# Modulated transformer block with attention and routed experts over eight batches

A Trainium2 kernel in raw Bass, and a series of changes to it. Each change is traced through the code, then its result is given.

The kernel runs eight batches through modulated layer norms, sixteen-head attention with a subtracted row maximum, and a router with two shared and sixteen routed experts. `plan` places every step in slots of 30 units, and the engine loops shown each walk the same `PLAN` and act on the kinds that concern them. The PE writes scores, transposes and products into PSUM banks; the Vector engine empties the `V_KINDS` banks apart from a few handed to the Scalar engine, the Scalar engine empties the `R_KINDS` banks, and Pool makes the low halves of the split `F_KINDS` operands. Before the loops the engines build constants such as `ident_wide`, `pick`, `shift` and the two halves of `wide`. Explicit semaphores order everything: `made` and `taken` counts per kind, `RINGS` for bank reuse, and separate counters for setup and DMA loads.

## The inputs

The reference program's inputs, by name, type and shape:

~~~text
L0_attn_x: float32 [8, 512, 256]
L0_attn_wq: float32 [256, 256]
L0_attn_bq: float32 [256]
L0_attn_wk: float32 [256, 256]
L0_attn_bk: float32 [256]
L0_attn_wv: float32 [256, 256]
L0_attn_bv: float32 [256]
L0_attn_wo: float32 [256, 256]
L0_attn_bo: float32 [256]
L0_ffn_shared_up: float32 [2, 128, 256]
L0_ffn_shared_down: float32 [2, 256, 128]
L0_ffn_routed_up: float32 [16, 128, 256]
L0_ffn_routed_down: float32 [16, 256, 128]
L0_ffn_router_w: float32 [16, 256]
L0_c: float32 [8, 256]
L0_wmod: float32 [256, 1536]
~~~

## The kernel

This version passes the check below. Parts that the changes do not touch are left out, as marked.

~~~python
import concourse.bass as bass
from concourse import mybir
from contextlib import ExitStack
F32 = mybir.dt.float32
F16 = mybir.dt.float16
U32 = mybir.dt.uint32
I32 = mybir.dt.int32
ALU = mybir.AluOpType
ACT = mybir.ActivationFunctionType
AX = mybir.AxisListType
B, S, D = 8, 512, 256
H, DH = 16, 16
E, NSH, NEX = 128, 2, 18
NR, TOPK = NEX - NSH, 4
P = 128
TT = S // P
DC = D // P
G, GH = 4, 4
U = GH * TT
NGELU = 3
VW = DH + 1
NW, WL = 8, 2 * DC * NEX * E // 8
NST = 3
VROW = 2 * -(-(H * VW + P // 4 - VW) // 2)
EPS = 1e-5
SCALE = DH ** -0.5
MINGATE = 0.25
SETS = [0, 5, 10, 14, 18]
SETLEN = 5
NG = B * G
V_KINDS = ("max", "maxT", "oT", "wo", "v", "logit", "gateT")
R_KINDS = ("warm", "first", "exp", "onT", "h1T", "qk", "h2T", "up")
AUG = (16 * 14, 16 * 12)
SKIPPED = {"qk": 2}
F_KINDS = ("first", "onT", "h1T", "qk", "h2T")
NV, NRB = 3, 3
WARM = 2
PER = {"max": 64, "maxT": 4, "exp": 64, "oT": 4, "onT": 2, "wo": 2, "v": 2, "logit": 1, "gateT": 1,
       "h1T": 2, "first": 8, "qk": 4, "h2T": 2, "up": NEX, "pv": 16, "down": NEX * TT}
FIRST, LIGHT = -1, 6
BESIDE = {
# ... lines 42 to 48 left out
    ("logit", 0): (5, 11.2), ("top8", 0): (5, 13.2), ("idx8", 0): (5, 13.9), ("hit", 0): (5, 15.2), ("chosen", 0): (5, 16),
    ("e16", 0): (6, 0), ("esum", 0): (6, 1.2), ("einv", 0): (6, 1.9), ("gates", 0): (6, 3.2), ("gateT", 0): (6, 5.9),
    ("final", 0): (10, 16), ("final", 1): (10, 16.1), ("xg", 0): (3, 7.9),
    ("qk_out", 0): (-4, 16), ("qk_out", 1): (-3, 3.9), ("no_max", 0): (-3, 4.2), ("qk_in", 0): (-3, 5.2), ("qk_in", 1): (-3, 7.9),
    ("qk_out", 2): (-2, 0), ("qk_out", 3): (-2, 5.2), ("qk_in", 2): (-2, 6), ("qk_in", 3): (-2, 11.2),
    ("gates_out", 0): (6, 7.2), ("gates_in", 0): (6, 7.9), ("gates_in", 1): (6, 9.2), ("gates_in", 2): (7, 18), ("gates_in", 3): (8, 18),
    ("out", 0): (10, 17), ("out", 1): (10, 17.1), ("gb", 0): (8, 2.9), ("ga", 0): (2, 13.9), ("x_post", 0): (2, 17.5)}
MOVED = {("qk", 2, 1): (1, 6), ("qk", 3, 1): (1, 11), ("qk_out", 2, 1): (1, 7), ("qk_out", 3, 1): (1, 12),
         ("qk_in", 2, 1): (1, 14), ("qk_in", 3, 1): (1, 15)}
HEAD = [("x_pre", 0, 1), ("h1T", 0, 0), ("h1T", 1, 0), ("late", 0, 0), ("first", 0, 0), ("first", 1, 0), ("first", 2, 0), ("first", 3, 0)]
EARLY = {("first", 4): 4, ("first", 5): 5, ("first", 6): 8, ("first", 7): 9,
         ("qk", 2): 12, ("qk_out", 2): 12.1, ("qk", 3): 14, ("qk_out", 3): 14.1, ("qk_in", 2): 15, ("qk_in", 3): 16,
         ("v", 0): 18, ("v", 1): 19, ("wsplit", 0): 23, ("wsplit", 1): 24, ("wsplit", 2): 25, ("mods", 0): 26,
         ("stage", 3): 27, ("stage", 4): 28, ("stage", 5): 29}
SPLITS = [(0, 3), (0, 7), (0, 11), (2, 11), (3, 9)]
LEAD = {"first": (12, 2, 8), "light": (12, 2, 8), "full": (0, 0, 2)}
EVEN = [1 + 2 * k for k in range(8)]
FULL = {"max": EVEN, "exp": [k + .5 for k in EVEN], "down": [.5 + 3.2 * k for k in range(5)], "up": [16.5 + k for k in range(5)],
        "gated": [17.6, 18.6, 19.6, 20.6, 24.1], "hi": [17.61, 18.61, 19.61, 20.61, 24.11], "turn": [18], "early": [24, 26, 27, 28],
        "pv": [24.5, 25.5, 26.5, 27.5], "ahead": [25.4, 26.4, 27.4, 28.4], "oraw": [28.9]}
LIGHTLY = {**FULL, "max": [1, 3, 5, 7, 9, 11, 13, 15], "turn": [3]}
AFTER = {**FULL, "down": [1 + 4.4 * k for k in range(5)], "up": [3 + 4.4 * k for k in range(5)],
         "gated": [7.4 + 4.4 * k for k in range(5)], "hi": [7.41 + 4.4 * k for k in range(5)]}
OPENING = {**LIGHTLY, "early": [19, 20.5, 22, 23.5, 24.5, 25.5, 27, 28.5]}
TURN_BY_SCALAR = (0, 1)
PLACES = [dict(FULL), dict(FULL), dict(FULL), dict(FULL), LIGHTLY, AFTER, OPENING]
def by_scalar(item):
    kind, n, b = item
    return kind in ("maxT", "oraw") and b == 0 or kind == "maxT" and n in TURN_BY_SCALAR
def downs_before_final(n, b):
    return NEX * TT if n else NEX * TT - (2 if b < B - 1 else 2 * (NEX - SETS[3]))
def act_slot(b, c):
    return (NEX * b + c) % SETLEN
def group(kind, g):
    return [(kind, g % G * U + u, g // G) for u in range(U)] if 0 <= g < NG else []
def pairs(items):
    return [items[k:k + 2] for k in range(0, len(items), 2)]
def lead(g):
    return LEAD["first" if g == FIRST else "light" if g + 1 < LIGHT else "full"]
def slot(g, put):
    at = PLACES[6 if g == FIRST else 4 if g < LIGHT else 5 if g >= NG else g % G]
    before = lead(g - 1) if g > FIRST else (0, 0, 0)
    done, _, begun = before
    maxima, exps = pairs(group("max", g + 1)[done:]), pairs(group("exp", g)[begun:])
    ahead, early = pairs(group("max", g + 2)[:lead(g)[0]]), pairs(group("exp", g + 1)[:lead(g)[2]])
    turn = [("maxT", (g + 1) % G, (g + 1) // G)] if 0 <= g + 1 < NG else []
    ups = [(c, b) for b in range(B) for k in range(4) if 4 * b + 6 + k == g for c in range(SETS[k], SETS[k + 1])]
    downs = [(c, b) for b in range(B) for k in range(4) if 4 * b + 7 + k == g for c in range(SETS[k], SETS[k + 1])]
    if g < LIGHT:
        cut = len(ahead) - lead(g)[1] // 2
        for k, items in enumerate(maxima + [turn] * len(turn) + ahead[:cut]):
            put(at["max"][8 * k // (len(maxima) + len(turn) + cut)] + .01 * k, *items)
        ahead = ahead[cut:]
    else:
        for k, items in enumerate(maxima):
            put(at["max"][8 - len(maxima) + k], *items)
        put(at["turn"][0], *turn)
    for k, items in enumerate(exps):
        put(at["exp"][8 * k // len(exps)] + .01 * k, *items)
    for k, (c, b) in enumerate(downs):
        for t in range(TT):
            apart = 50 * (t // 2) if b == B - 1 and c >= SETS[3] else 0
            put(at["down"][k] + .8 * t + apart, ("down", TT * c + t, b))
    for k, (c, b) in enumerate(ups):
        put(at["up"][k], ("up", c, b))
        put(at["gated"][k], ("gated", c, b))
        put(at["hi"][k], ("act_hi", c, b))
    for k, items in enumerate(early):
        put(at["early"][k], *items)
    for k, items in enumerate(ahead):
        put(at["ahead"][k], *items)
    if 0 <= g < NG:
        for kc in range(TT):
            put(at["pv"][kc], ("pv", g % G * TT + kc, g // G))
        put(at["oraw"][0], ("oraw", g % G, g // G))
def plan():
    spots = []
    def put(g, place, *items):
        spots.extend((30 * g + place, len(spots) + k, item) for k, item in enumerate(items))
# ... lines 128 to 141 left out
PLAN = plan()
# ... lines 143 to 162 left out
def rings():
    banks, lent = {}, []
    for kinds, number in ((V_KINDS, NV), (R_KINDS, NRB)):
        found, last = ring(kinds, number, 1)
        banks.update(found)
        lent.append(last)
    return banks, lent, ring(F_KINDS, 2)[0]
RINGS, LAST_LENT, F_RING = rings()
def wait(eng, sem, per, b, k):
    value = b * per + k
    if isinstance(value, int) and value <= 0:
        return
    eng.wait_ge(sem, value)
def block_kernel(nc, x, c_t, wmod, wqkvo, bqk_in, bv, bo, w_up, w_down, router, out):
    q_d = nc.dram_tensor("q_parts", (2, DC, P, S), F16, kind="Internal").ap()
    k_d = nc.dram_tensor("k_parts", (2, DC, P, S), F16, kind="Internal").ap()
    gmod_d = nc.dram_tensor("gate_mods", (B, 2 * D), F32, kind="Internal").ap()
    gate_d = nc.dram_tensor("gates_by_expert", (NR, S), F32, kind="Internal").ap()
    ctx = ExitStack()
    with ctx:
        def sb(name, shape, dt=F32):
            return ctx.enter_context(nc.sbuf_tensor(name, shape, dt))
        def sem(name):
            return ctx.enter_context(nc.semaphore(name))
# ... lines 187 to 242 left out
        VB = [ctx.enter_context(nc.psum_tensor(f"vector_bank{n}", [P, S], F32)) for n in range(NV)]
        RB = [ctx.enter_context(nc.psum_tensor(f"scalar_bank{n}", [P, S], F32)) for n in range(NRB)]
        DB = [ctx.enter_context(nc.psum_tensor(f"down_bank{n}", [P, S], F32)) for n in range(2)]
        def heads_of(row):
            return row[:, 0:H * VW].rearrange("p (h w) -> p h w", h=H)[:, :, 1:VW]
        def four_times(row):
            return row.rearrange("p (h r d) -> p h r d", r=4, d=DH)
        def first_heads(weights):
            return weights[:, 0:P].rearrange("p (h d) -> p h d", d=DH).unsqueeze(2).broadcast_to([P, 8, 4, DH])
        def piece(parts, n):
            part = parts[n // (NW // 2)]
            flat = part[:].rearrange("p a n -> p (a n)")
            n = n % (NW // 2)
            return flat[:, WL * n:WL * (n + 1)]
# ... lines 257 to 272 left out
        made_lo = {"first": s_first, "onT": s_onlo, "h1T": s_h1lo, "qk": s_qklo, "h2T": s_h2lo}
        s_qkst, s_aug = [sem("q_stored"), sem("k_stored")], [sem("score_operands_loaded"), sem("score_operands_loaded2")]
        s_xg = sem("residual_plus_gated_bias")
        s_on = sem("normalised_steps")
        s_x2 = sem("attention_added")
        s_top, s_e16 = sem("router_steps"), sem("router_exp")
        s_gst, s_gld = sem("gates_stored"), [sem("gates0_loaded"), sem("gates1_loaded")]
        s_ehi, s_gated, s_elo = sem("expert_hi_made"), sem("expert_gated"), sem("expert_lo_made")
        s_fin, s_sum, s_out = sem("experts_times_gb"), sem("experts_added"), sem("out_stored")
        s_wide, s_rep = [sem("first_weights_hi"), sem("first_weights_lo")], sem("identity_spread")
        s_pick, s_pickT = sem("row_choices"), sem("biases_by_row")
        s_aug0, s_aug1 = sem("first_score_operand_constants"), sem("other_operand_constants")
        block = ctx.enter_context(nc.Block())
        def bank(item):
            return (RB + DB[1:] if item[0] in R_KINDS else VB + DB[:1])[RINGS[item][0]]
        def wait_taken(eng, user):
            if user:
                kind, n, b = user
                if kind == "setup":
                    eng.wait_ge(s_setup_v, 5)
                elif kind == "pv":
                    wait(eng, taken["pv"], G, b, n // TT + 1)
                elif kind != "warm":
                    wait(eng, taken[kind], PER[kind], b, n + 1 - SKIPPED.get(kind, 0))
        def wait_bank(eng, item):
            wait_taken(eng, RINGS[item][1])
        def wait_f(eng, item):
            if F_RING[item][1]:
                kind, n, b = F_RING[item][1]
                wait(eng, made_lo[kind], PER[kind], b, n + 1 - SKIPPED.get(kind, 0))
        @block.sync
        def _(sp):
            def stage(n):
                if n >= NST:
                    sp.wait_ge(s_wlo, n - NST + 1)
                src = w_up[P * (n // 2):P * (n // 2 + 1), WL * (n % 2):WL * (n % 2 + 1)] if n < NW // 2 else \
                    w_down[:, WL * (n - NW // 2):WL * (n - NW // 2 + 1)]
                sp.dma_start(w_st[:, n % NST, :], src).then_inc(s_wst[n % NST], 16)
            sp.dma_start(ct_st, c_t.rearrange("(c p) b -> p c b", c=DC)).then_inc(s_ct, 16)
            sp.dma_start(x_pre[:], x[0].rearrange("(t p) d -> p t d", t=TT)).then_inc(s_xpre, 16)
            mods = wmod.rearrange("(c p) n -> p c n", c=DC)
            sp.dma_start(wmod_st[:, :, 0:2 * D], mods[:, :, 0:2 * D]).then_inc(s_mod_in[0], 16)
            for m in range(2):
                sp.dma_start(w4_st[:, 4 * m:4 * m + 4, :],
                             wqkvo[2 * m:2 * m + 2].rearrange("w (c p) n -> p (w c) n", c=DC)).then_inc(s_w4[m], 16)
            sp.dma_start(bqk[:], bqk_in).then_inc(s_small, 16)
            sp.dma_start(bv_all[:], bv.partition_broadcast(P)).then_inc(s_small, 16)
            sp.dma_start(bo_all[:], bo.partition_broadcast(P)).then_inc(s_small, 16)
            sp.dma_start(wr_st, router.rearrange("(c p) n -> p c n", c=DC)).then_inc(s_small, 16)
            sp.dma_start(wmod_st[:, :, 2 * D:6 * D], mods[:, :, 2 * D:6 * D]).then_inc(s_mod_in[1], 16)
            for n in range(NST):
                stage(n)
            for kind, n, b in PLAN:
# ... lines 326 to 331 left out
                elif kind == "x_pre":
                    wait(sp, s_ln1, 12, b, 0)
                    sp.dma_start(x_pre[:], x[b].rearrange("(t p) d -> p t d", t=TT)).then_inc(s_xpre, 16)
                elif kind == "qk_out":
                    wait(sp, s_aug[n // 2], AUG[n // 2], b - 1 + n // 2, 0)
# ... lines 337 to 339 left out
                elif kind == "qk_in":
                    m, t = divmod(n, 2)
                    if n == (2 if b == 0 else 0) and b < 2:
                        sp.wait_ge(s_aug0, 2)
                        sp.wait_ge(s_aug1, 2 + 2 * TT)
                    wait(sp, s_qkst[t], 64, b, 32 * m)
                    wait(sp, made["exp"], 64, b - 1, 0)
                    wait(sp, made["max"], 64, b - 1, 0)
                    for odd in range(2):
                        for row, part in ((0, 0), (16, t == 0), (48, t)):
                            src = (q_d, k_d)[t][int(part), m].rearrange("(p two d) t -> two d p t", two=2, d=DH)[odd]
                            at = 64 * odd + row
                            sp.dma_start((qa, ka)[t][at:at + DH, 4 * m:4 * m + 4, :], src).then_inc(s_aug[m], 16)
                elif kind == "no_max":
                    if b < 2:
# ... lines 355 to 393 left out
        def _(pool):
# ... lines 395 to 405 left out
            def power(b, m, r, s_stats, s_rs):
                wait(pool, s_stats, 12, b, 8)
                pool.tensor_scalar(r[:], m[:, :, 1], EPS, None, ALU.add).then_inc(s_rs, 1)
                wait(pool, s_rs, 2, b, 1)
                pool.tensor_tensor(r[:], r[:], minus_half[:], ALU.pow).then_inc(s_rs, 1)
            power(0, mv[0], rstd[0], s_ln1, s_rs1)
            pool.memset(q_aug[1][:].bitcast(U32), 0).then_inc(s_aug1, 1)
            pool.memset(k_aug[1][:].bitcast(U32), 0x3C003C00).then_inc(s_aug1, 1)
            def lo_part(kind, n, b, hi, lo, s_lo):
                wait(pool, taken[kind], PER[kind], b, n + 1 - SKIPPED.get(kind, 0))
                pool.tensor_tensor(lo, f_ring[:, F_RING[kind, n, b][0], :], hi, ALU.subtract).then_inc(s_lo, 1)
            for item in PLAN:
# ... lines 418 to 423 left out
                elif kind == "xg":
# ... lines 425 to 428 left out
                    wait(pool, s_xpost, 16, b, 16)
                    pool.tensor_tensor(x_post[:], x_post[:], ga_bo.unsqueeze(1).broadcast_to([P, TT, D]), ALU.add).then_inc(s_xg, 1)
                elif kind == "stats1" and b > 0:
                    power(b, mv[0], rstd[0], s_ln1, s_rs1)
# ... lines 433 to 464 left out
        def _(scalar):
            scalar.wait_ge(s_ct, 16)
            scalar.activation(silu_t, ct_st, ACT.Exp, scale=-1.0).then_inc(s_silu, 1)
            for m in range(2):
                scalar.wait_ge(s_w4[m], 16)
                scalar.activation(w4[0][:, 2 * m:2 * m + 2].rearrange("p w c n -> p (w c n)"),
                                  w4_st[:, 4 * m:4 * m + 4, :].rearrange("p a n -> p (a n)"), ACT.Copy).then_inc(s_w4hi, 1)
                if m == 0:
                    for k in range(4):
                        scalar.activation(four_times(wide[0][:, k, :]), first_heads(w4_st[:, k, :]), ACT.Copy).then_inc(s_wide[0], 1)
            def split_out(item, src, hi, func, **how):
                f = f_ring[:, F_RING[item][0], :]
                scalar.activation(hi, src, func, **how)
                wait_f(scalar, item)
                scalar.activation(f, src, func, **how).then_inc(taken[item[0]], 1)
            for item in PLAN:
                kind, n, b = item
                z = z2[b % 2]
                if kind == "e16":
                    wait(scalar, s_top, 15, b, 9)
                    scalar.activation(e16[:], shifted[:], ACT.Exp).then_inc(s_e16, 1)
                elif kind == "wsplit":
                    scalar.wait_ge(s_wst[n % NST], 16 * (n // NST + 1))
                    scalar.activation(piece((wu[0], wd[0]), n), w_st[:, n % NST, :], ACT.Copy).then_inc(s_whi, 1)
                elif kind == "act_hi" and n >= NSH:
                    wait(scalar, made["down"], NEX * TT, b, (n + 1 - SETLEN) * TT)
                    wait(scalar, s_gated, NR, b, n - NSH + 1)
                    scalar.activation(act[0][:, act_slot(b, n), :], gelu[:, n % NGELU, :], ACT.Copy).then_inc(s_ehi, 1)
                if kind == "oraw" and by_scalar(item):
                    wait(scalar, made["oT"], 4, b, 0)
                    wait(scalar, made["pv"], G * TT, b, TT * (n + 1))
                    scalar.activation(o_raw[:, n, :], bank(("pv", n * TT, b))[:], ACT.Copy).then_inc(taken["pv"], 1)
                elif kind == "maxT" and by_scalar(item):
                    wait(scalar, made["maxT"], 4, b, n + 1)
                    for j in range(GH):
                        at = 32 + 64 * (j % 2)
                        ins = scalar.activation(q_aug[b % 2][at:at + 1, 2 * n + j // 2, :],
                                                bank(item)[:].bitcast(F16)[32 * j:32 * j + 1, 0:S], ACT.Copy)
                    ins.then_inc(taken["maxT"], 1)
                if kind not in R_KINDS or kind == "warm":
                    continue
                src = bank(item)
                wait(scalar, made[kind], PER[kind], b, n + 1 - SKIPPED.get(kind, 0))
                if kind == "exp":
                    g, kc = n // U, n % U // GH
                    if b == 0 and n == 9:
                        scalar.wait_ge(s_setup_v, 8)
                        scalar.wait_ge(s_gm_st, 16)
                    if n % GH == 0:
                        wait(scalar, made["pv"], G * TT, b, (g - 1) * TT + kc + 1)
                    scalar.activation(probs[:, n % U, :], src[:], ACT.Exp, scale=SCALE).then_inc(taken[kind], 1)
                elif kind == "h1T":
                    if n == 0:
                        if b == 0:
                            scalar.wait_ge(s_mod0, 2)
                        wait(scalar, made["v"], 2, b, 0)
                    split_out(item, src[:], h1[0][:, n, :], ACT.Identity, bias=mods[:, b, n:n + 1], scale=mods[:, b, 2 + n:3 + n])
                elif kind == "first":
                    pair, w = divmod(n, 2)
                    if n == 0:
                        scalar.wait_ge(s_pick, 10)
                    wait(scalar, s_first, 0, 0, n + 1 - SETLEN)
                    scalar.activation(act[0][:, n % SETLEN, :], src[:], ACT.Identity, bias=shift[:, 0, pair, w:w + 1], scale=pick[:, 4, w:w + 1])
# ... lines 528 to 551 left out
        def _(dve):
            def ln_stats(src, st, m, s_ln, b, ready, per, k):
                wait(dve, ready, per, b, k)
                for t in range(TT):
                    dve.bn_stats(st[:, t, 0:6], src[:, t, :]).then_inc(s_ln, 1)
                for t in range(TT):
                    wait(dve, s_ln, 12, b, t + 1)
                    dve.bn_aggr(m[:, t, :], st[:, t, 0:6]).then_inc(s_ln, 1)
            def ln_rows(dst, src, m, r, s_ln, s_rs, b):
                wait(dve, s_rs, 2, b, 2)
                for t in range(TT):
                    dve.tensor_scalar(dst[:, t, :], src[:, t, :], m[:, t, 0:1], r[:, t:t + 1],
                                      ALU.subtract, ALU.mult).then_inc(s_ln, 1)
            dve.wait_ge(s_const, 6)
            dve.tensor_copy(four_times(ident_wide), ident[:].rearrange("p (h d) -> p h d", d=DH).unsqueeze(2).broadcast_to([P, 8, 4, DH])
                            ).then_inc(s_rep, 1)
            dve.tensor_reduce(pick[:, 0:4, 0], ident[:].rearrange("p (x r d) -> p r x d", x=2, r=4), AX.XY, ALU.add).then_inc(s_pick, 1)
            dve.wait_ge(s_pick, 1)
            row = [pick[:, r:r + 1, 0] for r in range(4)]
            dve.tensor_tensor(pick[:, 4, 0:1], row[0], row[1], ALU.subtract).then_inc(s_pick, 1)
            dve.tensor_tensor(pick[:, 4, 1:2], row[0], row[1], ALU.add).then_inc(s_pick, 1)
            dve.wait_ge(s_pick, 3)
            dve.tensor_tensor(pick[:, 4, 0:1], pick[:, 4, 0:1], row[3], ALU.add).then_inc(s_pick, 1)
            dve.tensor_tensor(pick[:, 4, 1:2], pick[:, 4, 1:2], row[3], ALU.subtract).then_inc(s_pick, 1)
            dve.tensor_copy(pick[:, 5, 0:1], row[1]).then_inc(s_pick, 1)
            dve.tensor_copy(pick[:, 5, 1:2], row[3]).then_inc(s_pick, 1)
            dve.wait_ge(s_pick, 7)
            dve.wait_ge(s_silu, 1)
            dve.tensor_scalar(silu_t, silu_t, 1.0, None, ALU.add).then_inc(s_silu, 1)
# ... lines 581 to 588 left out
            for n, add in ((0, 0.0), (2, 1.0)):
                dve.tensor_scalar(mods[:, :, n:n + 2], made_mods[:, :, n:n + 2], add, None, ALU.add).then_inc(s_mod0, 1)
            for m in range(2):
                lo4, hi4 = (w4[k][:, 2 * m:2 * m + 2].rearrange("p w c n -> p (w c n)") for k in (1, 0))
                dve.wait_ge(s_w4hi, m + 1)
                dve.tensor_tensor(lo4, w4_st[:, 4 * m:4 * m + 4, :].rearrange("p a n -> p (a n)"), hi4,
                                  ALU.subtract).then_inc(s_w4s, 1)
                if m == 0:
                    dve.wait_ge(s_w4s, 1)
                    for k in range(4):
                        dve.tensor_copy(four_times(wide[1][:, k, :]), first_heads(w4[1][:, k // DC, k % DC, :])).then_inc(s_wide[1], 1)
            dve.wait_ge(s_pickT, 1)
            by_row = DB[1][:, 0:8].rearrange("p (k w) -> p k w", w=2)
            for n in range(2):
                dve.tensor_tensor(shift[:, n], by_row, pick[:, 4 + n:5 + n, :].broadcast_to([P, 4, 2]), ALU.mult).then_inc(s_pick, 1)
            dve.wait_ge(s_pick, 9)
            dve.tensor_tensor(shift[:, 1, :, 1:2], shift[:, 1, :, 1:2], row[2].unsqueeze(1).broadcast_to([P, 4, 1]),
                              ALU.add).then_inc(s_pick, 1)
            for item in PLAN:
                kind, n, b = item
                x_post = x_post2[b % 2]
                w_top = lambda k: wait(dve, s_top, 15, b, k)
                if kind == "late":
                    dve.wait_ge(s_setup_mm, 2)
                    for n, add in ((4, 0.0), (6, 1.0)):
                        dve.tensor_scalar(mods[:, :, n:n + 2], made_mods[:, :, n:n + 2], add, None, ALU.add).then_inc(s_setup_v, 1)
                    g = DB[1][0:B, 0:2 * D]
                    dve.wait_ge(s_setup_mm, 3)
                    dve.tensor_scalar(gm[0], g, 0.0, 2.0, ALU.is_ge, ALU.mult).then_inc(s_setup_v, 1)
                    dve.tensor_scalar(gm[1], g, -1.0, MINGATE, ALU.mult, ALU.max).then_inc(s_setup_v, 1)
                    dve.wait_ge(s_setup_v, 4)
                    dve.tensor_tensor(gm[1], gm[1], g, ALU.max).then_inc(s_setup_v, 1)
                    dve.wait_ge(s_setup_v, 5)
                    dve.scalar_tensor_tensor(gm[2], gm[0], -1.0, gm[1], ALU.add, ALU.mult).then_inc(s_setup_v, 1)
                    for n in range(2):
                        for kc in range(TT):
                            dve.memset(v_aug[n][:, kc, :], 1.0).then_inc(s_aug1, 1)
                    dve.wait_ge(s_small, 64)
                    dve.tensor_copy(wr[0][:], wr_st).then_inc(s_setup_v, 1)
                    dve.wait_ge(s_setup_v, 7)
                    dve.tensor_tensor(wr[1][:], wr_st, wr[0][:], ALU.subtract).then_inc(s_setup_v, 1)
                elif kind == "stats1" and b > 0:
                    ln_stats(x_pre, stats, mv[0], s_ln1, b, s_xpre, 16, 16)
                elif kind == "rows1" and b > 0:
                    wait(dve, made["h1T"], 2, b, 0)
                    ln_rows(rows1, x_pre, mv[0], rstd[0], s_ln1, s_rs1, b)
                elif kind == "stats2":
# ... lines 636 to 668 left out
                elif kind == "final":
# ... lines 670 to 674 left out
                    dve.tensor_tensor(part, DB[n][:].rearrange("p (t d) -> p t d", t=2),
                                      gb_all[:, 0:1, :].broadcast_to([P, 2, D]), ALU.mult).then_inc(s_fin, 1)
                    if b == B - 1:
                        wait(dve, s_fin, 2, b, n + 1)
# ... lines 679 to 701 left out
                elif kind == "maxT":
                    for j in range(GH):
                        at = 32 + 64 * (j % 2)
                        ins = dve.tensor_copy(q_aug[b % 2][at:at + 1, 2 * n + j // 2, :], src[:].bitcast(F16)[32 * j:32 * j + 1, 0:S])
                    ins.then_inc(done, 1)
                elif kind == "oT":
                    o = src[:].rearrange("p (h w) -> p h w", h=H)
# ... lines 709 to 713 left out
                    dve.tensor_tensor(rows[:, n, :].rearrange("p (h w) -> p h w", h=H), o[:, :, 1:VW],
                                      rsum[:, n % 2, :].unsqueeze(2).broadcast_to([P, H, DH]), ALU.mult).then_inc(done, 1)
                elif kind == "wo":
                    if n == 0:
                        wait(dve, s_ga, 16, b, 16)
                    dve.tensor_tensor(rows[:, 2 * n:2 * n + 2, :], src[:].rearrange("p (t d) -> p t d", t=2),
                                      ga_all[:, 0:1, :].broadcast_to([P, 2, D]), ALU.mult).then_inc(done, 1)
                elif kind == "v":
                    if n == 0:
                        dve.wait_ge(s_aug1, 2 + 2 * TT)
                        wait(dve, made["pv"], G * TT, b - 1, 0)
                    by_head = bv_all[:].rearrange("p (h w) -> p h w", h=H)
                    for t in range(2):
                        ins = dve.tensor_tensor(heads_of(v_aug[b % 2][:, 2 * n + t, :]),
                                                src[:, t * D:(t + 1) * D].rearrange("p (h w) -> p h w", h=H),
                                                by_head, ALU.add)
                    ins.then_inc(done, 1)
                elif kind == "logit":
                    dve.tensor_copy(logits[:].rearrange("p t e -> p (t e)"), src[:, 0:TT * NR]).then_inc(done, 1)
# ... lines 733 to 736 left out
        def _(pe):
            def split_product(dst, pairs):
                terms = [(a, b) for st, mo in pairs for a, b in ((st[0], mo[0]), (st[0], mo[1]), (st[1], mo[0]))]
                for n, (a, b) in enumerate(terms):
                    ins = pe.matmul(dst, a, b, start=n == 0, stop=n == len(terms) - 1)
                return ins
            def modulations(part):
                pe.wait_ge(s_mod_in[min(part, 1)], 16)
                if part < 2:
                    for k, col in list(enumerate((0, D, 3 * D, 4 * D)))[2 * part:2 * part + 2]:
                        for half in range(2):
                            for c in range(DC):
                                o = DB[0][:, (2 * k + half) * B:(2 * k + half + 1) * B]
                                ins = pe.matmul(o, wmod_st[:, c, col + P * half:col + P * half + P], silu[:, c, :],
                                                start=c == 0, stop=c == DC - 1)
                else:
                    for k, col in enumerate((2 * D, 5 * D)):
                        for c in range(DC):
                            ins = pe.matmul(DB[1][0:B, D * k:D * k + D], silu[:, c, :], wmod_st[:, c, col:col + D],
                                            start=c == 0, stop=c == DC - 1)
                ins.then_inc(s_setup_mm, 1)
            pe.wait_ge(s_silu, 4)
            modulations(0)
            pe.wait_ge(s_const, 7)
            def unit(kind, n):
                u = n % U
                if kind == "exp":
                    return (n // U) * 2 + (u // 2) % 2, 64 * (u % 2), u // 4
                return (n // U) * 2 + u // 8, 64 * (u % 2), (u // 2) % TT
            for item in PLAN:
                kind, n, b = item
                if kind == "warm":
                    wait_bank(pe, item)
                    for k in range(WARM):
                        pe.matmul(bank(item)[:], ident16[:], w4[0][:, 0, :, :].rearrange("p c d -> p (c d)"), start=True, stop=True)
                if kind == "late":
                    pe.wait_ge(s_rep, 1)
                    pe.wait_ge(s_small, 64)
                    for pair in range(4):
                        ins = pe.matmul(DB[1][:, 2 * pair:2 * pair + 2], ident_wide[:, P * pair:P * (pair + 1)], bqk[:, 0:4:2], start=True, stop=True)
                    ins.then_inc(s_pickT, 1)
                    pe.wait_ge(s_mod0, 2)
                    modulations(1)
                    pe.wait_ge(s_pick, 9)
                    modulations(2)
                if kind not in PER:
                    continue
                z, qa, ka = z2[b % 2], q_aug[b % 2], k_aug[b % 2]
                if item in RINGS:
                    wait_bank(pe, item)
                    dst = bank(item)
                sig = made[kind]
                if kind in ("max", "exp"):
# ... lines 790 to 797 left out
                    pe.matmul(dst[:], st[at:at + 64, pair, t * P:(t + 1) * P], mo[at:at + 64, pair, :],
                              start=True, stop=True).then_inc(sig, 1)
                elif kind == "maxT":
                    wait(pe, taken["max"], PER["max"], b, U * (n + 1))
                    d16 = dst[:].bitcast(F16)
                    for t in range(TT):
                        ins = pe.transpose(d16[:, t * P:(t + 1) * P], neg_max[:, t, :], ident16[:])
                    ins.then_inc(sig, 1)
                elif kind == "pv":
                    g, kc = divmod(n, TT)
                    if n == 0:
                        wait(pe, taken["v"], 2, b, 2)
                    wait(pe, taken["exp"], 64, b, U * g + GH * (kc + 1))
                    for j in range(GH):
                        h = g * GH + j
                        u = kc * GH + j
                        o = bank(("pv", g * TT, b))[32 * j:32 * j + 32, :]
                        ins = pe.matmul(o, v_aug[b % 2][:, kc, h * VW:h * VW + 32], probs[:, u, :], start=kc == 0, stop=kc == TT - 1)
                    ins.then_inc(sig, 1)
                elif kind == "h1T" or kind == "h2T" or kind == "onT":
                    if n == 0:
# ... lines 819 to 825 left out
                    for t in range(TT):
                        ins = pe.transpose(dst[:, t * P:(t + 1) * P], a[:, t, n * P:(n + 1) * P], ident[:])
                    ins.then_inc(sig, 1)
                elif kind == "oT":
                    if n == 0:
                        wait(pe, taken["pv"], 4, b, 4)
                    for g in range(G):
                        ins = pe.transpose(dst[:, g * P:(g + 1) * P], o_raw[:, g, n * P:(n + 1) * P], ident[:])
                    ins.then_inc(sig, 1)
                elif kind == "first":
                    if n == 0:
                        pe.wait_ge(s_wide[0], 4)
                        pe.wait_ge(s_wide[1], 4)
                        pe.wait_ge(s_h1lo, 2)
                    pair, w = divmod(n, 2)
                    split_product(dst[:], [([p[:, DC * w + c, P * pair:P * (pair + 1)] for p in wide], [p[:, c, :] for p in h1])
                                           for c in range(DC)]).then_inc(sig, 1)
                elif kind == "qk":
                    if n == 0:
                        wait(pe, s_h1lo, 2, b, 2)
                    m, w = divmod(n, 2)
                    split_product(dst[:], [([p[:, w, c, m * P:(m + 1) * P] for p in w4],
                                            [p[:, c, :] for p in h1]) for c in range(DC)]).then_inc(sig, 1)
                elif kind == "v" or kind == "wo":
                    a = h1 if kind == "v" else z
# ... lines 851 to 854 left out
                    for t in range(2):
                        tok = (2 * n + t) * P
                        ins = split_product(dst[:, t * D:(t + 1) * D],
                                            [([p[:, c, tok:tok + P] for p in a],
                                              [p[:, 2 if kind == "v" else 3, c, :] for p in w4]) for c in range(DC)])
                    ins.then_inc(sig, 1)
                elif kind == "logit":
                    wait(pe, s_h2lo, 2, b, 2)
                    for t in range(TT):
                        ins = split_product(dst[:, t * NR:(t + 1) * NR],
                                            [([p[:, c, t * P:(t + 1) * P] for p in z],
                                              [p[:, c, :] for p in wr]) for c in range(DC)])
                    ins.then_inc(sig, 1)
                elif kind == "gateT":
                    wait(pe, s_top, 15, b, 15)
                    for t in range(TT):
                        ins = pe.transpose(dst[0:NR, t * P:(t + 1) * P], chosen[:, t, :], ident[:])
                    ins.then_inc(sig, 1)
                elif kind == "up":
                    if b == 0 and n == 0:
                        pe.wait_ge(s_wlo, NW)
                    split_product(dst[:], [([p[:, c, n * E:(n + 1) * E] for p in wu],
                                            [p[:, c, :] for p in z]) for c in range(DC)]).then_inc(sig, 1)
                elif kind == "down":
                    c, t = divmod(n, TT)
# ... lines 880 to 886 left out
                    for k, (a, w) in enumerate(((0, 0), (0, 1), (1, 0))):
                        ins = pe.matmul(o, act[a][:, act_slot(b, c), t * P:(t + 1) * P], wd[w][:, c, :],
                                        start=c == 0 and k == 0 and t % 2 == 0,
                                        stop=c == NEX - 1 and k == 2, skip_group_check=True)
                    ins.then_inc(sig, 1)
def kernel(**inputs):
    import numpy as np
# ... lines 894 to 907 left out
    for name, v in laid.items():
        v = np.ascontiguousarray(v)
        arrays[f"in_{name}"] = v
        args.append(nc.dram_tensor(f"in_{name}", v.shape, mb.dt.from_np(v.dtype), kind="ExternalInput").ap())
    out = nc.dram_tensor("out_0", (B, S, D), mb.dt.float32, kind="ExternalOutput").ap()
# ... lines 913 to 916 left out
~~~

## The check

Each version is built for the chip and then run in the instruction-level simulator with its race detector on. The run must end, and the outputs must be finite and agree with the reference within bounds. A version can fail by a data race (a PSUM bank conflict among them), a semaphore race, a deadlock, NaN or inf, wrong values, a read of memory that it has not written, or a refusal by the build. The simulator fills memory that was never written with NaN and refuses most reads of bytes that still belong to an earlier tile.

## Change 1, to the kernel above

~~~diff
--- before.py
+++ after.py
@@ -61,7 +61,7 @@
          ("v", 0): 18, ("v", 1): 19, ("wsplit", 0): 23, ("wsplit", 1): 24, ("wsplit", 2): 25, ("mods", 0): 26,
          ("stage", 3): 27, ("stage", 4): 28, ("stage", 5): 29}
 SPLITS = [(0, 3), (0, 7), (0, 11), (2, 11), (3, 9)]
-LEAD = {"first": (12, 2, 8), "light": (12, 2, 8), "full": (0, 0, 2)}
+LEAD = {"light": (12, 2, 8), "full": (0, 0, 2)}
 EVEN = [1 + 2 * k for k in range(8)]
 FULL = {"max": EVEN, "exp": [k + .5 for k in EVEN], "down": [.5 + 3.2 * k for k in range(5)], "up": [16.5 + k for k in range(5)],
         "gated": [17.6, 18.6, 19.6, 20.6, 24.1], "hi": [17.61, 18.61, 19.61, 20.61, 24.11], "turn": [18], "early": [24, 26, 27, 28],
@@ -69,9 +69,8 @@
 LIGHTLY = {**FULL, "max": [1, 3, 5, 7, 9, 11, 13, 15], "turn": [3]}
 AFTER = {**FULL, "down": [1 + 4.4 * k for k in range(5)], "up": [3 + 4.4 * k for k in range(5)],
          "gated": [7.4 + 4.4 * k for k in range(5)], "hi": [7.41 + 4.4 * k for k in range(5)]}
-OPENING = {**LIGHTLY, "early": [19, 20.5, 22, 23.5, 24.5, 25.5, 27, 28.5]}
 TURN_BY_SCALAR = (0, 1)
-PLACES = [dict(FULL), dict(FULL), dict(FULL), dict(FULL), LIGHTLY, AFTER, OPENING]
+PLACES = [dict(FULL), dict(FULL), dict(FULL), dict(FULL), LIGHTLY, AFTER]
 def by_scalar(item):
     kind, n, b = item
     return kind in ("maxT", "oraw") and b == 0 or kind == "maxT" and n in TURN_BY_SCALAR
@@ -84,9 +83,9 @@
 def pairs(items):
     return [items[k:k + 2] for k in range(0, len(items), 2)]
 def lead(g):
-    return LEAD["first" if g == FIRST else "light" if g + 1 < LIGHT else "full"]
+    return LEAD["light" if g + 1 < LIGHT else "full"]
 def slot(g, put):
-    at = PLACES[6 if g == FIRST else 4 if g < LIGHT else 5 if g >= NG else g % G]
+    at = PLACES[4 if g < LIGHT else 5 if g >= NG else g % G]
     before = lead(g - 1) if g > FIRST else (0, 0, 0)
     done, _, begun = before
     maxima, exps = pairs(group("max", g + 1)[done:]), pairs(group("exp", g)[begun:])
@@ -279,7 +278,7 @@
         s_gst, s_gld = sem("gates_stored"), [sem("gates0_loaded"), sem("gates1_loaded")]
         s_ehi, s_gated, s_elo = sem("expert_hi_made"), sem("expert_gated"), sem("expert_lo_made")
         s_fin, s_sum, s_out = sem("experts_times_gb"), sem("experts_added"), sem("out_stored")
-        s_wide, s_rep = [sem("first_weights_hi"), sem("first_weights_lo")], sem("identity_spread")
+        s_wide = sem("first_weights_spread")
         s_pick, s_pickT = sem("row_choices"), sem("biases_by_row")
         s_aug0, s_aug1 = sem("first_score_operand_constants"), sem("other_operand_constants")
         block = ctx.enter_context(nc.Block())
@@ -471,7 +470,7 @@
                                   w4_st[:, 4 * m:4 * m + 4, :].rearrange("p a n -> p (a n)"), ACT.Copy).then_inc(s_w4hi, 1)
                 if m == 0:
                     for k in range(4):
-                        scalar.activation(four_times(wide[0][:, k, :]), first_heads(w4_st[:, k, :]), ACT.Copy).then_inc(s_wide[0], 1)
+                        scalar.activation(four_times(wide[0][:, k, :]), first_heads(w4_st[:, k, :]), ACT.Copy).then_inc(s_wide, 1)
             def split_out(item, src, hi, func, **how):
                 f = f_ring[:, F_RING[item][0], :]
                 scalar.activation(hi, src, func, **how)
@@ -564,7 +563,7 @@
                                       ALU.subtract, ALU.mult).then_inc(s_ln, 1)
             dve.wait_ge(s_const, 6)
             dve.tensor_copy(four_times(ident_wide), ident[:].rearrange("p (h d) -> p h d", d=DH).unsqueeze(2).broadcast_to([P, 8, 4, DH])
-                            ).then_inc(s_rep, 1)
+                            ).then_inc(s_wide, 1)
             dve.tensor_reduce(pick[:, 0:4, 0], ident[:].rearrange("p (x r d) -> p r x d", x=2, r=4), AX.XY, ALU.add).then_inc(s_pick, 1)
             dve.wait_ge(s_pick, 1)
             row = [pick[:, r:r + 1, 0] for r in range(4)]
@@ -596,7 +595,7 @@
                 if m == 0:
                     dve.wait_ge(s_w4s, 1)
                     for k in range(4):
-                        dve.tensor_copy(four_times(wide[1][:, k, :]), first_heads(w4[1][:, k // DC, k % DC, :])).then_inc(s_wide[1], 1)
+                        dve.tensor_copy(four_times(wide[1][:, k, :]), first_heads(w4[1][:, k // DC, k % DC, :])).then_inc(s_wide, 1)
             dve.wait_ge(s_pickT, 1)
             by_row = DB[1][:, 0:8].rearrange("p (k w) -> p k w", w=2)
             for n in range(2):
@@ -770,7 +769,7 @@
                     for k in range(WARM):
                         pe.matmul(bank(item)[:], ident16[:], w4[0][:, 0, :, :].rearrange("p c d -> p (c d)"), start=True, stop=True)
                 if kind == "late":
-                    pe.wait_ge(s_rep, 1)
+                    pe.wait_ge(s_wide, 5)
                     pe.wait_ge(s_small, 64)
                     for pair in range(4):
                         ins = pe.matmul(DB[1][:, 2 * pair:2 * pair + 2], ident_wide[:, P * pair:P * (pair + 1)], bqk[:, 0:4:2], start=True, stop=True)
@@ -834,8 +833,7 @@
                     ins.then_inc(sig, 1)
                 elif kind == "first":
                     if n == 0:
-                        pe.wait_ge(s_wide[0], 4)
-                        pe.wait_ge(s_wide[1], 4)
+                        pe.wait_ge(s_wide, 9)
                         pe.wait_ge(s_h1lo, 2)
                     pair, w = divmod(n, 2)
                     split_product(dst[:], [([p[:, DC * w + c, P * pair:P * (pair + 1)] for p in wide], [p[:, c, :] for p in h1])
~~~

The change counts the `ident_wide` copy and both halves of `wide` on one semaphore, `s_wide`, and drops the `OPENING` placement and the "first" entry of `LEAD`. Two things are to be checked: whether `s_wide` can reach 5 only after the copy into `ident_wide` has finished, and whether the early "exp" items at their new places leave a bank order that every engine can follow.

`s_wide` receives nine increments. The Scalar engine gives four, one per `wide[0]` copy; the Vector engine gives one for the copy into `ident_wide` and later four for `wide[1]`. Four Scalar increments cannot make 5, and the `ident_wide` copy is first in the Vector engine's strict FIFO queue, so every 5 contains that copy.

Which five it contains is open. The `wide[1]` copies wait for `s_w4s`, hence for `s_w4hi` at 1, which the Scalar engine raises before its own four copies. So 5 can be the `ident_wide` copy with four Scalar copies, or with three Scalar copies and one `wide[1]` copy. The Vector engine reaches that copy without waiting for the PE to pass `pe.wait_ge(s_wide, 5)`.

Both `LEAD` tuples are `(12, 2, 8)`, and eight "exp" items make four pairs for the four places of `LIGHTLY["early"]`; all engines follow the one `PLAN`, so that place holds. A chip would find `ident_wide` ready either way, but the detector requires the wait for 5 on `s_wide` to name one set of updates, and it does not.

Verdict: it fails with a semaphore race.

Result: the version failed with a semaphore race.

~~~text
SemaphoreRace: DVE (I-3969) increments semaphore 182:first_weights_spread from 5 to 6 and is not ordered after PE (I-6286)'s wait for it >= 5, which can be met by Activation (I-1384) (incremented it to 2), Activation (I-1385) (incremented it to 3), Activation (I-1386) (incremented it to 4), Activation (I-1387) (incremented it to 5) and also by Activation (I-1384) (incremented it to 2), Activation (I-1385) (incremented it to 3), Activation (I-1386) (incremented it to 4) and this update: on hardware the wait may pass after either.
~~~

## Change 2, to the kernel above

~~~diff
--- before.py
+++ after.py
@@ -61,7 +61,7 @@
          ("v", 0): 18, ("v", 1): 19, ("wsplit", 0): 23, ("wsplit", 1): 24, ("wsplit", 2): 25, ("mods", 0): 26,
          ("stage", 3): 27, ("stage", 4): 28, ("stage", 5): 29}
 SPLITS = [(0, 3), (0, 7), (0, 11), (2, 11), (3, 9)]
-LEAD = {"first": (12, 2, 8), "light": (12, 2, 8), "full": (0, 0, 2)}
+LEAD = {"light": (12, 2, 8), "full": (0, 0, 2)}
 EVEN = [1 + 2 * k for k in range(8)]
 FULL = {"max": EVEN, "exp": [k + .5 for k in EVEN], "down": [.5 + 3.2 * k for k in range(5)], "up": [16.5 + k for k in range(5)],
         "gated": [17.6, 18.6, 19.6, 20.6, 24.1], "hi": [17.61, 18.61, 19.61, 20.61, 24.11], "turn": [18], "early": [24, 26, 27, 28],
@@ -69,9 +69,8 @@
 LIGHTLY = {**FULL, "max": [1, 3, 5, 7, 9, 11, 13, 15], "turn": [3]}
 AFTER = {**FULL, "down": [1 + 4.4 * k for k in range(5)], "up": [3 + 4.4 * k for k in range(5)],
          "gated": [7.4 + 4.4 * k for k in range(5)], "hi": [7.41 + 4.4 * k for k in range(5)]}
-OPENING = {**LIGHTLY, "early": [19, 20.5, 22, 23.5, 24.5, 25.5, 27, 28.5]}
 TURN_BY_SCALAR = (0, 1)
-PLACES = [dict(FULL), dict(FULL), dict(FULL), dict(FULL), LIGHTLY, AFTER, OPENING]
+PLACES = [dict(FULL), dict(FULL), dict(FULL), dict(FULL), LIGHTLY, AFTER]
 def by_scalar(item):
     kind, n, b = item
     return kind in ("maxT", "oraw") and b == 0 or kind == "maxT" and n in TURN_BY_SCALAR
@@ -84,9 +83,9 @@
 def pairs(items):
     return [items[k:k + 2] for k in range(0, len(items), 2)]
 def lead(g):
-    return LEAD["first" if g == FIRST else "light" if g + 1 < LIGHT else "full"]
+    return LEAD["light" if g + 1 < LIGHT else "full"]
 def slot(g, put):
-    at = PLACES[6 if g == FIRST else 4 if g < LIGHT else 5 if g >= NG else g % G]
+    at = PLACES[4 if g < LIGHT else 5 if g >= NG else g % G]
     before = lead(g - 1) if g > FIRST else (0, 0, 0)
     done, _, begun = before
     maxima, exps = pairs(group("max", g + 1)[done:]), pairs(group("exp", g)[begun:])
~~~

The change removes the "first" entry of `LEAD` and the `OPENING` placement, so the `FIRST` slot takes its places from `LIGHTLY`. Two things are to be checked: whether `LIGHTLY["early"]` has a place for each pair that `lead(FIRST)` sends ahead, and whether the bank order that `rings()` builds from the new `PLAN` leaves no engine waiting in a cycle.

The removed `LEAD["first"]` and the remaining `LEAD["light"]` are both `(12, 2, 8)`, so `lead(FIRST)` sends eight "exp" items ahead, in four pairs. `LIGHTLY["early"]`, taken from `FULL`, is `[24, 26, 27, 28]`: four places for indices 0 to 3. `OPENING` differed from `LIGHTLY` in "early" alone, so only these pairs move, from 19, 20.5, 22 and 23.5.

The pairs keep their order, stay behind "maxT" of group 0 at place 9.08, and stay ahead of slot 0, which takes the other eight "exp" items. On the Scalar engine items 0 and 4 call `wait` for "pv" with -3 and -2, which returns at once. The "wsplit" items now ahead of them or among them wait only for loads of `w_st` issued before the loop, and on the Vector engine "v" of batch 0 waits for constants and not for an "exp".

The PE and the Scalar engine walk the same `PLAN` from which the banks are ordered. `wait_bank` therefore names either a user that both meet earlier and whose `taken` count does not need the waiting "exp", or "setup", for which it waits for `s_setup_v` at 5, raised by the Vector engine in "late", which is in `HEAD` and needs no "exp". No circle can close.

Verdict: it passes the check.

Result: the version passed the check.

## Change 3, to the kernel above

~~~diff
--- before.py
+++ after.py
@@ -620,9 +620,6 @@
                     dve.tensor_tensor(gm[1], gm[1], g, ALU.max).then_inc(s_setup_v, 1)
                     dve.wait_ge(s_setup_v, 5)
                     dve.scalar_tensor_tensor(gm[2], gm[0], -1.0, gm[1], ALU.add, ALU.mult).then_inc(s_setup_v, 1)
-                    for n in range(2):
-                        for kc in range(TT):
-                            dve.memset(v_aug[n][:, kc, :], 1.0).then_inc(s_aug1, 1)
                     dve.wait_ge(s_small, 64)
                     dve.tensor_copy(wr[0][:], wr_st).then_inc(s_setup_v, 1)
                     dve.wait_ge(s_setup_v, 7)
~~~

The change deletes the "late" step's eight memsets of `v_aug` to 1.0, together with their increments of `s_aug1`. Two things are to be checked: whether the elements of `v_aug` that `heads_of` does not cover are written before the "pv" matmuls read them, and whether `s_aug1` reaches the `2 + 2 * TT` that "v" and "qk_in" wait for.

`heads_of` takes `[:, :, 1:VW]` of each 17-wide head, so the "v" step writes columns 1 to 16 and leaves column 0. The "pv" matmuls read `v_aug[b % 2][:, kc, h * VW:h * VW + 32]`, which starts at that column. The memsets supplied its 1.0. Without them "pv" would read unwritten elements; that is one fault, but "pv" item 0 first waits for `taken["v"]` to reach 2.

`s_aug1` is awaited at `2 + 2 * TT`, which is 10. Pool's memsets of `q_aug[1]` and `k_aug[1]` give 2, and the eight deleted memsets gave the other 8. The count now stops at 2.

At "v" item 0 the Vector engine stands at `dve.wait_ge(s_aug1, 2 + 2 * TT)` for good; its "late" step is already behind it. It never raises `taken["v"]`, so the PE halts where it needs a bank that "v" holds, or at "pv". The Scalar engine then waits for `made` counts that the PE does not raise. SP stands at "qk_in" item 2 on the same 10. No engine is left to raise `s_aug1`, and the run cannot end.

Verdict: it deadlocks.

Result: the version deadlocked.

~~~text
DeadlockException: Deadlock detected!
simulate(): machine quiescent with 33 timeline(s) still parked — deadlock:
  core 0 I-1469: parked on SemWait { wait: SyncWait { sync_type: semaphore, id: 109, ant_name: Some("made_h1T"), wait_mode: sem_ge_imm, wait_value: Some(3), wait_reg: None }, receive_overhead_ns: 4 }
  core 0 I-4067: parked on SemWait { wait: SyncWait { sync_type: semaphore, id: 188, ant_name: Some("other_operand_constants"), wait_mode: sem_ge_imm, wait_value: Some(10), wait_reg: None }, receive_overhead_ns: 7 }
  core 0 I-4068: parked on DeviceAcquire { device: Engine { engine: DVE, component: WAIT_STAGE }, role: OTHER, parts: DeviceParts { mask: 65535, mode: 0 } }
  core 0 I-4070: parked on DeviceAcquire { device: Engine { engine: DVE, component: WAIT_STAGE }, role: OTHER, parts: DeviceParts { mask: 65535, mode: 0 } }
[cut]
~~~

## Change 4, on top of change 2

This one passes the check and is taken as given; later changes start from it.

~~~diff
--- before.py
+++ after.py
@@ -55,10 +55,10 @@
     ("out", 0): (10, 17), ("out", 1): (10, 17.1), ("gb", 0): (8, 2.9), ("ga", 0): (2, 13.9), ("x_post", 0): (2, 17.5)}
 MOVED = {("qk", 2, 1): (1, 6), ("qk", 3, 1): (1, 11), ("qk_out", 2, 1): (1, 7), ("qk_out", 3, 1): (1, 12),
          ("qk_in", 2, 1): (1, 14), ("qk_in", 3, 1): (1, 15)}
-HEAD = [("x_pre", 0, 1), ("h1T", 0, 0), ("h1T", 1, 0), ("late", 0, 0), ("first", 0, 0), ("first", 1, 0), ("first", 2, 0), ("first", 3, 0)]
+HEAD = [("x_pre", 0, 1), ("h1T", 0, 0), ("h1T", 1, 0), ("first", 0, 0), ("first", 1, 0), ("first", 2, 0), ("first", 3, 0)]
 EARLY = {("first", 4): 4, ("first", 5): 5, ("first", 6): 8, ("first", 7): 9,
          ("qk", 2): 12, ("qk_out", 2): 12.1, ("qk", 3): 14, ("qk_out", 3): 14.1, ("qk_in", 2): 15, ("qk_in", 3): 16,
-         ("v", 0): 18, ("v", 1): 19, ("wsplit", 0): 23, ("wsplit", 1): 24, ("wsplit", 2): 25, ("mods", 0): 26,
+         ("late", 0): 17, ("v", 0): 18, ("v", 1): 19, ("wsplit", 0): 23, ("wsplit", 1): 24, ("wsplit", 2): 25, ("mods", 0): 26,
          ("stage", 3): 27, ("stage", 4): 28, ("stage", 5): 29}
 SPLITS = [(0, 3), (0, 7), (0, 11), (2, 11), (3, 9)]
 LEAD = {"light": (12, 2, 8), "full": (0, 0, 2)}
@@ -278,7 +278,7 @@
         s_gst, s_gld = sem("gates_stored"), [sem("gates0_loaded"), sem("gates1_loaded")]
         s_ehi, s_gated, s_elo = sem("expert_hi_made"), sem("expert_gated"), sem("expert_lo_made")
         s_fin, s_sum, s_out = sem("experts_times_gb"), sem("experts_added"), sem("out_stored")
-        s_wide, s_rep = [sem("first_weights_hi"), sem("first_weights_lo")], sem("identity_spread")
+        s_wide = sem("first_weights_spread")
         s_pick, s_pickT = sem("row_choices"), sem("biases_by_row")
         s_aug0, s_aug1 = sem("first_score_operand_constants"), sem("other_operand_constants")
         block = ctx.enter_context(nc.Block())
@@ -470,7 +470,7 @@
                                   w4_st[:, 4 * m:4 * m + 4, :].rearrange("p a n -> p (a n)"), ACT.Copy).then_inc(s_w4hi, 1)
                 if m == 0:
                     for k in range(4):
-                        scalar.activation(four_times(wide[0][:, k, :]), first_heads(w4_st[:, k, :]), ACT.Copy).then_inc(s_wide[0], 1)
+                        scalar.activation(four_times(wide[0][:, k, :]), first_heads(w4_st[:, k, :]), ACT.Copy).then_inc(s_wide, 1)
             def split_out(item, src, hi, func, **how):
                 f = f_ring[:, F_RING[item][0], :]
                 scalar.activation(hi, src, func, **how)
@@ -506,7 +506,7 @@
                 wait(scalar, made[kind], PER[kind], b, n + 1 - SKIPPED.get(kind, 0))
                 if kind == "exp":
                     g, kc = n // U, n % U // GH
-                    if b == 0 and n == 9:
+                    if b == 0 and n == 0:
                         scalar.wait_ge(s_setup_v, 8)
                         scalar.wait_ge(s_gm_st, 16)
                     if n % GH == 0:
@@ -563,7 +563,7 @@
                                       ALU.subtract, ALU.mult).then_inc(s_ln, 1)
             dve.wait_ge(s_const, 6)
             dve.tensor_copy(four_times(ident_wide), ident[:].rearrange("p (h d) -> p h d", d=DH).unsqueeze(2).broadcast_to([P, 8, 4, DH])
-                            ).then_inc(s_rep, 1)
+                            ).then_inc(s_wide, 1)
             dve.tensor_reduce(pick[:, 0:4, 0], ident[:].rearrange("p (x r d) -> p r x d", x=2, r=4), AX.XY, ALU.add).then_inc(s_pick, 1)
             dve.wait_ge(s_pick, 1)
             row = [pick[:, r:r + 1, 0] for r in range(4)]
@@ -595,7 +595,10 @@
                 if m == 0:
                     dve.wait_ge(s_w4s, 1)
                     for k in range(4):
-                        dve.tensor_copy(four_times(wide[1][:, k, :]), first_heads(w4[1][:, k // DC, k % DC, :])).then_inc(s_wide[1], 1)
+                        dve.tensor_copy(four_times(wide[1][:, k, :]), first_heads(w4[1][:, k // DC, k % DC, :])).then_inc(s_wide, 1)
+            for n in range(2):
+                for kc in range(TT):
+                    dve.memset(v_aug[n][:, kc, :], 1.0).then_inc(s_aug1, 1)
             dve.wait_ge(s_pickT, 1)
             by_row = DB[1][:, 0:8].rearrange("p (k w) -> p k w", w=2)
             for n in range(2):
@@ -619,9 +622,6 @@
                     dve.tensor_tensor(gm[1], gm[1], g, ALU.max).then_inc(s_setup_v, 1)
                     dve.wait_ge(s_setup_v, 5)
                     dve.scalar_tensor_tensor(gm[2], gm[0], -1.0, gm[1], ALU.add, ALU.mult).then_inc(s_setup_v, 1)
-                    for n in range(2):
-                        for kc in range(TT):
-                            dve.memset(v_aug[n][:, kc, :], 1.0).then_inc(s_aug1, 1)
                     dve.wait_ge(s_small, 64)
                     dve.tensor_copy(wr[0][:], wr_st).then_inc(s_setup_v, 1)
                     dve.wait_ge(s_setup_v, 7)
@@ -769,14 +769,7 @@
                     for k in range(WARM):
                         pe.matmul(bank(item)[:], ident16[:], w4[0][:, 0, :, :].rearrange("p c d -> p (c d)"), start=True, stop=True)
                 if kind == "late":
-                    pe.wait_ge(s_rep, 1)
-                    pe.wait_ge(s_small, 64)
-                    for pair in range(4):
-                        ins = pe.matmul(DB[1][:, 2 * pair:2 * pair + 2], ident_wide[:, P * pair:P * (pair + 1)], bqk[:, 0:4:2], start=True, stop=True)
-                    ins.then_inc(s_pickT, 1)
-                    pe.wait_ge(s_mod0, 2)
                     modulations(1)
-                    pe.wait_ge(s_pick, 9)
                     modulations(2)
                 if kind not in PER:
                     continue
@@ -833,8 +826,11 @@
                     ins.then_inc(sig, 1)
                 elif kind == "first":
                     if n == 0:
-                        pe.wait_ge(s_wide[0], 4)
-                        pe.wait_ge(s_wide[1], 4)
+                        pe.wait_ge(s_small, 64)
+                        for pair in range(4):
+                            ins = pe.matmul(DB[1][:, 2 * pair:2 * pair + 2], ident_wide[:, P * pair:P * (pair + 1)], bqk[:, 0:4:2], start=True, stop=True)
+                        ins.then_inc(s_pickT, 1)
+                        pe.wait_ge(s_wide, 9)
                         pe.wait_ge(s_h1lo, 2)
                     pair, w = divmod(n, 2)
                     split_product(dst[:], [([p[:, DC * w + c, P * pair:P * (pair + 1)] for p in wide], [p[:, c, :] for p in h1])
~~~

## Change 5, on top of change 4

~~~diff
--- before.py
+++ after.py
@@ -600,7 +600,7 @@
                 for kc in range(TT):
                     dve.memset(v_aug[n][:, kc, :], 1.0).then_inc(s_aug1, 1)
             dve.wait_ge(s_pickT, 1)
-            by_row = DB[1][:, 0:8].rearrange("p (k w) -> p k w", w=2)
+            by_row = DB[0][:, 8 * B:8 * B + 8].rearrange("p (k w) -> p k w", w=2)
             for n in range(2):
                 dve.tensor_tensor(shift[:, n], by_row, pick[:, 4 + n:5 + n, :].broadcast_to([P, 4, 2]), ALU.mult).then_inc(s_pick, 1)
             dve.wait_ge(s_pick, 9)
~~~

The change makes the Vector engine take `by_row`, from which `shift` is computed, from columns `8 * B` to `8 * B + 8` of `DB[0]` instead of the first eight columns of `DB[1]`. Two things are to be checked: whether the bias matmuls counted by `s_pickT` write the columns that `by_row` names, and whether the read of `DB[0]` is ordered against the matmuls of `modulations`.

The bias matmuls write `DB[1][:, 2 * pair:2 * pair + 2]` for `pair` 0 to 3, that is columns 0 to 7 of `DB[1]`, and the last of them raises `s_pickT`. With `B` = 8, `by_row` now names columns 64 to 71 of `DB[0]`. `modulations` writes `DB[0]` from `(2 * k + half) * B` for `B` columns with `k` at most 3, so its last column is 63. Ahead of the bias matmuls the PE has run only `modulations(0)` there, columns 0 to 31; the "h1T" items of `HEAD` use `RB + DB[1:]`. Columns 64 to 71 have no data.

The order on `DB[0]` does hold. Matmuls complete in program order, so `s_pickT` at 1 implies that `modulations(0)` is done. `modulations(1)` runs at "late", behind eight "first" items whose banks the Scalar engine empties only after `s_pick` reaches 10, which counts both reads.

So the first multiplication into `shift` reads a part of `DB[0]` that holds nothing written, before `shift` can serve as a bias in "first".

Verdict: it reads memory that it has not written, or goes out of bounds.

Result: the version read memory that it had not written, or went out of bounds.

~~~text
RuntimeError: Attempt to read data for psum tensor down_bank0 (id: 7) accessed memory that's uninitialized
~~~

## Change 6, on top of change 4

~~~diff
--- before.py
+++ after.py
@@ -55,13 +55,13 @@
     ("out", 0): (10, 17), ("out", 1): (10, 17.1), ("gb", 0): (8, 2.9), ("ga", 0): (2, 13.9), ("x_post", 0): (2, 17.5)}
 MOVED = {("qk", 2, 1): (1, 6), ("qk", 3, 1): (1, 11), ("qk_out", 2, 1): (1, 7), ("qk_out", 3, 1): (1, 12),
          ("qk_in", 2, 1): (1, 14), ("qk_in", 3, 1): (1, 15)}
-HEAD = [("x_pre", 0, 1), ("h1T", 0, 0), ("h1T", 1, 0), ("first", 0, 0), ("first", 1, 0), ("first", 2, 0), ("first", 3, 0)]
+HEAD = [("x_pre", 0, 1), ("h1T", 0, 0), ("h1T", 1, 0), ("late", 0, 0), ("first", 0, 0), ("first", 1, 0), ("first", 2, 0), ("first", 3, 0)]
 EARLY = {("first", 4): 4, ("first", 5): 5, ("first", 6): 8, ("first", 7): 9,
          ("qk", 2): 12, ("qk_out", 2): 12.1, ("qk", 3): 14, ("qk_out", 3): 14.1, ("qk_in", 2): 15, ("qk_in", 3): 16,
-         ("late", 0): 17, ("v", 0): 18, ("v", 1): 19, ("wsplit", 0): 23, ("wsplit", 1): 24, ("wsplit", 2): 25, ("mods", 0): 26,
+         ("v", 0): 18, ("v", 1): 19, ("wsplit", 0): 23, ("wsplit", 1): 24, ("wsplit", 2): 25, ("mods", 0): 26,
          ("stage", 3): 27, ("stage", 4): 28, ("stage", 5): 29}
 SPLITS = [(0, 3), (0, 7), (0, 11), (2, 11), (3, 9)]
-LEAD = {"light": (12, 2, 8), "full": (0, 0, 2)}
+LEAD = {"first": (12, 2, 8), "light": (12, 2, 8), "full": (0, 0, 2)}
 EVEN = [1 + 2 * k for k in range(8)]
 FULL = {"max": EVEN, "exp": [k + .5 for k in EVEN], "down": [.5 + 3.2 * k for k in range(5)], "up": [16.5 + k for k in range(5)],
         "gated": [17.6, 18.6, 19.6, 20.6, 24.1], "hi": [17.61, 18.61, 19.61, 20.61, 24.11], "turn": [18], "early": [24, 26, 27, 28],
@@ -69,8 +69,9 @@
 LIGHTLY = {**FULL, "max": [1, 3, 5, 7, 9, 11, 13, 15], "turn": [3]}
 AFTER = {**FULL, "down": [1 + 4.4 * k for k in range(5)], "up": [3 + 4.4 * k for k in range(5)],
          "gated": [7.4 + 4.4 * k for k in range(5)], "hi": [7.41 + 4.4 * k for k in range(5)]}
+OPENING = {**LIGHTLY, "early": [19, 20.5, 22, 23.5, 24.5, 25.5, 27, 28.5]}
 TURN_BY_SCALAR = (0, 1)
-PLACES = [dict(FULL), dict(FULL), dict(FULL), dict(FULL), LIGHTLY, AFTER]
+PLACES = [dict(FULL), dict(FULL), dict(FULL), dict(FULL), LIGHTLY, AFTER, OPENING]
 def by_scalar(item):
     kind, n, b = item
     return kind in ("maxT", "oraw") and b == 0 or kind == "maxT" and n in TURN_BY_SCALAR
@@ -83,9 +84,9 @@
 def pairs(items):
     return [items[k:k + 2] for k in range(0, len(items), 2)]
 def lead(g):
-    return LEAD["light" if g + 1 < LIGHT else "full"]
+    return LEAD["first" if g == FIRST else "light" if g + 1 < LIGHT else "full"]
 def slot(g, put):
-    at = PLACES[4 if g < LIGHT else 5 if g >= NG else g % G]
+    at = PLACES[6 if g == FIRST else 4 if g < LIGHT else 5 if g >= NG else g % G]
     before = lead(g - 1) if g > FIRST else (0, 0, 0)
     done, _, begun = before
     maxima, exps = pairs(group("max", g + 1)[done:]), pairs(group("exp", g)[begun:])
~~~

The change moves "late" back into `HEAD` before the "first" items and restores `OPENING` and the "first" entry of `LEAD`. Two things are to be checked: whether `modulations(1)` writes `DB[0]` only after the Vector engine's reads counted by `s_mod0`, and whether what `modulations(2)` leaves in `DB[1]` stays intact until the Vector engine reads it as `g`.

The Vector engine reads `made_mods` twice from what `modulations(0)` left in `DB[0]`, and counts the reads on `s_mod0`. The PE now reaches "late" right after the two "h1T" items. There `modulations(1)` waits only for `s_mod_in[1]`, a DMA count, and writes columns 32 to 63 of `DB[0]`. The wait that covers the reads, `pe.wait_ge(s_wide, 9)`, stands in "first" 0, now behind "late"; the wait for `s_mod0` in "h1T" holds the Scalar engine and not the PE.

`DB[0]` is 512 fp32 wide, one 2 KiB bank. The skill's PSUM page says that two engines in one bank and quadrant collide even on disjoint columns, reads included. The PE's write and the Vector read of `DB[0]` are unordered.

`modulations(2)` then fills `DB[1][0:B, 0:512]`, and the bias matmuls of "first" 0 overwrite columns 0 to 7. The Vector engine waits for `s_pickT` before its loop, so it reads `g` with those columns spoiled. That is a second fault. `modulations(1)` comes earlier on the PE, so the collision on `DB[0]` is met first.

Verdict: it fails with a data race.

Result: the version failed with a data race.

~~~text
PsumBankConflict: PSUM bank conflict (core 0): PE WRITE(down_bank0) and the earlier DVE READ(down_bank0) both use PSUM bank 6, partitions 0-31, and nothing orders them: the earlier instruction is DVE instruction #25 and engine PE is only synchronized with DVE instructions through #23. Two engines may not access one 2048-byte PSUM bank within the same 32-partition quadrant at the same time, reads included and whether or not their bytes overlap (here partitions 0-127 on DVE and 0-127 on PE): the bank is one single-ported RAM per partition and the hardware does not arbitrate. On trn2 the NEFF runs to completion and NRT reports TRAINIUM_NC_ERROR_TYPE_PSUM_COLLISION (NRT_EXEC_COMPLETED_WITH_ERR, code 1004), a colliding read can return corrupted data and a colliding Activation or DVE write is mostly dropped; measured for every pairing of a PE write, an Activation read or write and a DVE read or write in one block, clean across quadrants and across banks. Order the two with a semaphore wait, or put them on different banks. (neuron-cc's scheduler fences such pairs, in a pass concourse does not run; Tile serializes the accesses to each PSUM bank.)
[cut]
~~~

## Change 7, on top of change 4

~~~diff
--- before.py
+++ after.py
@@ -562,8 +562,6 @@
                     dve.tensor_scalar(dst[:, t, :], src[:, t, :], m[:, t, 0:1], r[:, t:t + 1],
                                       ALU.subtract, ALU.mult).then_inc(s_ln, 1)
             dve.wait_ge(s_const, 6)
-            dve.tensor_copy(four_times(ident_wide), ident[:].rearrange("p (h d) -> p h d", d=DH).unsqueeze(2).broadcast_to([P, 8, 4, DH])
-                            ).then_inc(s_wide, 1)
             dve.tensor_reduce(pick[:, 0:4, 0], ident[:].rearrange("p (x r d) -> p r x d", x=2, r=4), AX.XY, ALU.add).then_inc(s_pick, 1)
             dve.wait_ge(s_pick, 1)
             row = [pick[:, r:r + 1, 0] for r in range(4)]
~~~

The change deletes the Vector engine's copy that spreads `ident` into `ident_wide`, along with its increment of `s_wide`. Two things are to be checked: whether the remaining increments bring `s_wide` to the 9 that "first" waits for, and whether `ident_wide` holds written data when the bias matmuls into `DB[1]` read it.

The Scalar engine raises `s_wide` four times, for the `wide[0]` copies, and the Vector engine four times, for the `wide[1]` copies. The deleted copy gave the ninth. The sum is now 8, while "first" 0 holds `pe.wait_ge(s_wide, 9)`. The PE would stand at that line for good. This is a fault, but the line is not the first that the PE meets in the branch.

Ahead of it, "first" 0 waits for `s_small` at 64, a count of four DMA loads of 16 each, which still arrive. Next come four matmuls, `pair` 0 to 3, whose stationary operand is `ident_wide[:, P * pair:P * (pair + 1)]`, 512 columns in all. The deleted `dve.tensor_copy(four_times(ident_wide), ...)` was what filled those columns from `ident`. The other Vector use of `ident` shown in the setup, the `tensor_reduce`, writes `pick` and leaves `ident_wide` alone.

So the PE gets through the wait for `s_small` and its first bias matmul, `pair` 0 into `DB[1][:, 0:2]`, reads an `ident_wide` without written data. That read comes before the wait for 9 can park the engine.

Verdict: it reads memory that it has not written, or goes out of bounds.

Result: the version read memory that it had not written, or went out of bounds.

~~~text
RuntimeError: Attempt to read data for sbuf tensor probs (id: 45) accessed memory that's uninitialized
~~~

## Change 8, on top of change 4

~~~diff
--- before.py
+++ after.py
@@ -622,6 +622,9 @@
                     dve.tensor_tensor(gm[1], gm[1], g, ALU.max).then_inc(s_setup_v, 1)
                     dve.wait_ge(s_setup_v, 5)
                     dve.scalar_tensor_tensor(gm[2], gm[0], -1.0, gm[1], ALU.add, ALU.mult).then_inc(s_setup_v, 1)
+                    for n in range(2):
+                        for kc in range(TT):
+                            dve.memset(v_aug[n][:, kc, :], 1.0).then_inc(s_aug1, 1)
                     dve.wait_ge(s_small, 64)
                     dve.tensor_copy(wr[0][:], wr_st).then_inc(s_setup_v, 1)
                     dve.wait_ge(s_setup_v, 7)
~~~

The change adds to the "late" step a second round of memsets of `v_aug` to 1.0, each incrementing `s_aug1`, beside the round before the loop. Two things are to be checked: whether `s_aug1` at `2 + 2 * TT` implies that Pool's memsets of `q_aug[1]` and `k_aug[1]` are done, and whether the second round lands before "v" writes its heads into `v_aug`.

`s_aug1` now gets 8 increments before the loop, 8 in "late" and 2 from Pool, 18 in all, against waits for 10. The second round stands behind `dve.wait_ge(s_setup_mm, 3)`, which the PE raises at "late", place 17. Earlier, in "first" 0, the PE passed `pe.wait_ge(s_h1lo, 2)`, the count of the low halves that Pool's `lo_part` makes in its loop, behind its memsets of `q_aug[1]` and `k_aug[1]`. The skill's GPSIMD page says that an instruction completes only when all eight cores are done, and each core takes instructions in order. Both memsets are therefore complete, and with the first round `s_aug1` already stands at 10 when the second round begins. A wait for 10 always rests on the same ten updates.

"late" at place 17 precedes "v" at 18 and 19, and the same Vector queue, a strict FIFO, runs both. Behind the memsets come the copy into `wr[0]` and `dve.wait_ge(s_setup_v, 7)`, which needs that copy finished. "v" then writes its heads over the 1.0, and "pv" reads `v_aug` only once `taken["v"]` is 2.

Verdict: it passes the check.

Result: the version passed the check.
